# A change to a kernel

A Trainium2 kernel in Tile for eight cores. Each change is traced through the code before it is run; then its result is given, and at the end why.

## The inputs

From the reference program:

~~~python
kernel_name = 'mk_seq_preln_d1_jaxref_r4_40e712'
~~~

The reference program's inputs, by name, type and shape, before any split over the cores:

~~~text
L0_attn_x: bfloat16 [8, 512, 256]
L0_attn_ln1_w: bfloat16 [256]
L0_attn_ln1_b: bfloat16 [256]
L0_attn_q_w: bfloat16 [64, 256]
L0_attn_q_b: bfloat16 [64]
L0_attn_k_w: bfloat16 [64, 256]
L0_attn_k_b: bfloat16 [64]
L0_attn_v_w: bfloat16 [256, 256]
L0_attn_v_b: bfloat16 [256]
L0_attn_o_w: bfloat16 [256, 256]
L0_attn_o_b: bfloat16 [256]
L0_attn_ln2_w: bfloat16 [256]
L0_attn_ln2_b: bfloat16 [256]
L0_attn_f1_w: bfloat16 [1024, 256]
L0_attn_f1_b: bfloat16 [1024]
L0_attn_f2_w: bfloat16 [256, 1024]
L0_attn_f2_b: bfloat16 [256]
L0_ffn_W_fc: bfloat16 [1024, 256]
L0_ffn_ln_w: bfloat16 [1024]
L0_ffn_ln_b: bfloat16 [1024]
L0_ffn_W_proj: bfloat16 [256, 1024]
~~~

## The kernel

This version passes the check below. Lines that stand in the diff are not repeated here, as marked.

~~~python
import concourse.bass as bass
# ... lines 2 to 8 stand in the diff
ALU = mybir.AluOpType
AX = mybir.AxisListType
# ... lines 11 to 25 stand in the diff
        tc.tile_pool(name="ptr", bufs=2, space=PSUM) as ptr,
# ... lines 27 to 326 stand in the diff
~~~

## The check

Each version is built for the chip and then run in the instruction-level simulator with its race detector on. The run must end, and the outputs must be finite and agree with the reference within bounds. A version can fail by a data race, a semaphore race, a deadlock, NaN or inf, wrong values, a read of memory that it has not written, or a refusal by the build. The simulator fills memory that was never written with NaN and refuses most reads of bytes that still belong to an earlier tile. Tile gives a tile its slot at its first write; tiles of one tag take their slots in the order in which the code first writes them, while other ready work may be reordered; a deadlock over slots is found when the kernel is built.

## Change 1, to the kernel above

~~~diff
--- before.py
+++ after.py
@@ -2,7 +2,6 @@
 import concourse.tile as tile
 from concourse import mybir
 from concourse.masks import make_identity
-from concourse.kernels.custom_comms.mesh import tile_mesh_allgather_device
 FP = mybir.dt.float32
 BF = mybir.dt.bfloat16
 ACT = mybir.ActivationFunctionType
@@ -11,15 +10,20 @@
 PSUM = bass.MemoryType.PSUM
 GROUP = [list(range(8))]
 EPS = 1e-5
+CORES = ("core_a", "core_b", "hbm")
 def input_shard_spec():
-    return {"L0_attn_x": (("core_a", "core_b", "hbm"), None, None)}
+    return {
+        "L0_attn_x": (CORES, None, None),
+        "L0_attn_f1_w": (CORES, None),
+        "L0_attn_f1_b": (CORES,),
+        "L0_attn_f2_w": (None, CORES),
+        "L0_ffn_W_fc": (CORES, None),
+        "L0_ffn_W_proj": (None, CORES),
+        "L0_ffn_ln_w": (CORES,),
+        "L0_ffn_ln_b": (CORES,),
+    }
 def kernel(tc, ins, outs):
     nc = tc.nc
-    out = outs[0]
-    x = ins["L0_attn_x"]
-    g = lambda n: ins["L0_attn_" + n]
-    wfc, wpj = ins["L0_ffn_W_fc"], ins["L0_ffn_W_proj"]
-    lnw, lnb = ins["L0_ffn_ln_w"], ins["L0_ffn_ln_b"]
     with (
         tc.tile_pool(name="const", bufs=1) as cp,
         tc.tile_pool(name="work", bufs=2) as wp,
@@ -27,300 +31,358 @@
         tc.tile_pool(name="pmm", bufs=4, space=PSUM) as pmm,
         tc.tile_pool(name="psm", bufs=2, space=PSUM) as psm,
     ):
-        xs = cp.tile([128, 4, 256], BF, name="xs")
-        xsrc = x[0, :, :].rearrange("(c p) d -> p c d", p=128)
-        nc.sync.dma_start(xs[:, 0:2, :], xsrc[:, 0:2, :])
-        nc.scalar.dma_start(xs[:, 2:4, :], xsrc[:, 2:4, :])
-        qk = cp.tile([128, 256], BF, name="qk")
-        nc.sync.dma_start(qk[0:64, :], g("q_w")[:, :])
-        nc.scalar.dma_start(qk[64:128, :], g("k_w")[:, :])
-        vw = cp.tile([128, 2, 256], BF, name="vw")
-        nc.sync.dma_start(vw[:], g("v_w")[:, :].rearrange("(k p) d -> p k d", p=128))
-        ow = cp.tile([128, 2, 256], BF, name="ow")
-        nc.scalar.dma_start(ow[:], g("o_w")[:, :].rearrange("(k p) d -> p k d", p=128))
-        vecs = cp.tile([48, 128], BF, name="vecs")
-        nc.vector.memset(vecs[:], 0.0)
-        def vload(r, v, n):
-            nc.gpsimd.dma_start(vecs[r:r + n, :], v[:].rearrange("(k p) -> k p", k=n))
-        qkb = cp.tile([1, 128], BF, name="qkb")
-        vload(0, g("ln1_w"), 2)
-        vload(2, g("ln1_b"), 2)
-        nc.gpsimd.dma_start(qkb[0:1, 0:64], g("q_b")[:].unsqueeze(0))
-        nc.gpsimd.dma_start(qkb[0:1, 64:128], g("k_b")[:].unsqueeze(0))
-        vload(5, g("v_b"), 2)
-        vload(7, g("ln2_w"), 2)
-        vload(9, g("ln2_b"), 2)
-        vload(11, g("f1_b"), 8)
-        f1n = cp.tile([128, 8, 256], BF, name="f1n")
-        nc.sync.dma_start(f1n[:], g("f1_w")[:, :].rearrange("(k p) d -> p k d", p=128))
-        f2n = cp.tile([128, 2, 1024], BF, name="f2n")
-        nc.sync.dma_start(f2n[:], g("f2_w")[:, :].rearrange("(k p) d -> p k d", p=128))
-        fcn = cp.tile([128, 8, 256], BF, name="fcn")
-        nc.sync.dma_start(fcn[:], wfc[:, :].rearrange("(k p) d -> p k d", p=128))
-        pjn = cp.tile([128, 2, 1024], BF, name="pjn")
-        nc.sync.dma_start(pjn[:], wpj[:, :].rearrange("(k p) d -> p k d", p=128))
-        vload(19, lnw, 8)
-        vload(27, lnb, 8)
-        obr = cp.tile([128, 256], BF, name="obr")
-        nc.scalar.dma_start(obr[:], g("o_b")[:].unsqueeze(0).to_broadcast([128, 256]))
-        f2br = cp.tile([128, 256], BF, name="f2br")
-        nc.scalar.dma_start(f2br[:], g("f2_b")[:].unsqueeze(0).to_broadcast([128, 256]))
-        ident = cp.tile([128, 128], BF, name="ident")
-        make_identity(nc, ident[:])
-        mask = cp.tile([128, 128], BF, name="mask")
-        nc.gpsimd.memset(mask[:], 1.0)
-        nc.gpsimd.affine_select(out=mask[:], in_=mask[:], compare_op=ALU.is_ge, fill=0.0, base=0,
-                                pattern=[[1, 128]], channel_multiplier=-1)
-        nhalf = cp.tile([128, 4], FP, name="nhalf")
-        nc.vector.memset(nhalf[:], -0.5)
-        ones = cp.tile([128, 256], BF, name="ones")
-        nc.vector.memset(ones[:], 1.0)
-        vT = cp.tile([128, 48], FP, name="vT")
-        vTb = cp.tile([128, 48], BF, name="vTb")
-        pv = ptr.tile([128, 48], BF, name="pv", tag="tr")
-        nc.tensor.transpose(pv[:], vecs[:], ident[0:48, 0:48])
-        nc.vector.tensor_copy(vT[:], pv[:])
-        nc.vector.tensor_copy(vTb[:], pv[:])
+        body(tc, nc, ins, outs, cp, wp, ptr, pmm, psm)
+def body(tc, nc, ins, outs, cp, wp, ptr, pmm, psm):
+    out = outs[0]
+    x = ins["L0_attn_x"]
+    g = lambda n: ins["L0_attn_" + n]
+    V, S, G, T = nc.vector, nc.scalar, nc.gpsimd, nc.tensor
+    ident = cp.tile([128, 128], BF, name="ident")
+    make_identity(nc, ident[:])
+    nhalf = cp.tile([128, 4], FP, name="nhalf")
+    V.memset(nhalf[:], -0.5)
+    ones = cp.tile([128, 128], BF, name="ones")
+    V.memset(ones[:], 1.0)
+    onesf = cp.tile([128, 128], FP, name="onesf")
+    V.memset(onesf[:], 1.0)
+    epsr = cp.tile([1, 1], FP, name="epsr")
+    V.memset(epsr[:], 1e-6)
+    vt = cp.tile([128, 4, 257], BF, name="vt")
+    V.memset(vt[:, :, 256:257], 1.0)
+    xs = cp.tile([128, 4, 256], BF, name="xs")
+    xsrc = x[0, :, :].rearrange("(c p) d -> p c d", p=128)
+    nc.sync.dma_start(xs[:, 0, :], xsrc[:, 0, :])
+    nc.sync.dma_start(xs[:, 1, :], xsrc[:, 1, :])
+    qk = cp.tile([128, 256], BF, name="qk")
+    nc.sync.dma_start(qk[0:64, :], g("q_w")[:, :])
+    nc.sync.dma_start(qk[64:128, :], g("k_w")[:, :])
+    ow = cp.tile([128, 2, 256], BF, name="ow")
+    nc.sync.dma_start(ow[:], g("o_w")[:, :].rearrange("(k p) d -> p k d", p=128))
+    vw = cp.tile([128, 2, 256], BF, name="vw")
+    nc.sync.dma_start(vw[:], g("v_w")[:, :].rearrange("(k p) d -> p k d", p=128))
+    nc.sync.dma_start(xs[:, 2:4, :], xsrc[:, 2:4, :])
+    fpn = cp.tile([128, 2, 256], BF, name="fpn")
+    nc.sync.dma_start(fpn[:, 0, :], ins["L0_ffn_W_fc"][:, :])
+    nc.sync.dma_start(fpn[:, 1, :].rearrange("p (k h) -> p k h", k=2),
+                      ins["L0_ffn_W_proj"][:, :].rearrange("(k p) h -> p k h", p=128))
+    f1n = cp.tile([128, 256], BF, name="f1n")
+    nc.sync.dma_start(f1n[:], g("f1_w")[:, :])
+    f2n = cp.tile([128, 2, 128], BF, name="f2n")
+    nc.sync.dma_start(f2n[:], g("f2_w")[:, :].rearrange("(k p) h -> p k h", p=128))
+    obr = cp.tile([128, 256], BF, name="obr")
+    nc.sync.dma_start(obr[:], g("o_b")[:].unsqueeze(0).to_broadcast([128, 256]))
+    va = cp.tile([128, 7], BF, name="va")
+    def col(t, i, v, n, eng):
+        eng.dma_start(t[:, i:i + n], v[:].rearrange("(k p) -> p k", k=n))
+    with nc.allow_non_contiguous_dma(reason="vector columns"):
+        col(va, 0, g("ln1_w"), 2, nc.gpsimd)
+        col(va, 2, g("ln1_b"), 2, nc.gpsimd)
+        col(va, 4, g("v_b"), 2, nc.gpsimd)
+        nc.gpsimd.dma_start(va[0:64, 6:7], g("q_b")[:].unsqueeze(1))
+        nc.gpsimd.dma_start(va[64:128, 6:7], g("k_b")[:].unsqueeze(1))
+        vb = cp.tile([128, 7], BF, name="vb")
+        col(vb, 0, g("ln2_w"), 2, nc.sync)
+        col(vb, 2, g("ln2_b"), 2, nc.sync)
+        col(vb, 4, g("f1_b"), 1, nc.sync)
+        col(vb, 5, ins["L0_ffn_ln_w"], 1, nc.sync)
+        col(vb, 6, ins["L0_ffn_ln_b"], 1, nc.sync)
+    f2br = cp.tile([128, 256], BF, name="f2br")
+    nc.sync.dma_start(f2br[:], g("f2_b")[:].unsqueeze(0).to_broadcast([128, 256]))
+    mask = cp.tile([128, 128], BF, name="mask")
+    G.memset(mask[:], 1.0)
+    G.affine_select(out=mask[:], in_=mask[:], compare_op=ALU.is_ge, fill=0.0, base=0,
+                    pattern=[[1, 128]], channel_multiplier=-1)
+    gs = cp.tile([128, 2], FP, name="gs")
+    gr = cp.tile([128, 8, 2], FP, name="gr")
+    m1 = cp.tile([128, 514], BF, name="m1")
+    w12 = cp.tile([128, 8, 514], BF, name="w12")
+    m2 = cp.tile([128, 520], BF, name="m2")
+    w34 = cp.tile([128, 8, 520], BF, name="w34")
+    o = [cp.tile([128, 256], BF, name=f"o{c}") for c in range(4)]
+    every = [cp.tile([128, 8, 256], BF, name=f"every{c}") for c in range(4)]
+    with tc.collective(replica_groups=GROUP, sems=7,
+                       shared_outs=[gr[:], w12[:], w34[:]] + [e[:] for e in every]) as cc:
+        def bcast(i, dst, src):
+            inc = cc.remote_dma_broadcast_einops(dst, src, remote_sem=cc.sems[i], repeat="R p f -> S p R f")
+            cc.wait_inc(cc.sems[i], inc, acquire=[dst])
+        def stats(src):
+            st = wp.tile([128, 6], FP, name="st", bufs=4)
+            mv = wp.tile([128, 2], FP, name="mv", bufs=6)
+            V.bn_stats(st[:], src)
+            V.bn_aggr(mv[:], st[:])
+            return mv
+        def rstd(var, aff):
+            n = len(aff)
+            t = wp.tile([128, n], FP, name=f"rin{n}", bufs=4)
+            for i, (m_, a_) in enumerate(aff):
+                V.tensor_scalar(t[:, i:i + 1], var, m_, a_, ALU.mult, ALU.add)
+            r = wp.tile([128, n], FP, name=f"rs{n}", bufs=6)
+            G.tensor_tensor(r[:], t[:], nhalf[:, 0:n], ALU.pow)
+            return r
+        def transp(src, dst, copy):
+            p = ptr.tile([128, 2, 128], BF, name="p", tag="tr")
+            for k in range(2):
+                T.transpose(p[:, k, :], src[:, k * 128:(k + 1) * 128], ident[:])
+            copy(dst, p[:])
+        vcopy = V.tensor_copy
+        scopy = S.copy
         qkT = cp.tile([128, 2, 128], BF, name="qkT")
-        p = ptr.tile([128, 2, 128], BF, name="p", tag="tr")
-        for k in range(2):
-            nc.tensor.transpose(p[:, k, :], qk[:, k * 128:(k + 1) * 128], ident[:])
-        nc.scalar.copy(qkT[:], p[:])
+        qkTw = cp.tile([128, 2, 128], BF, name="qkTw")
         woT = cp.tile([128, 2, 256], BF, name="woT")
-        p = ptr.tile([128, 2, 256], BF, name="p", tag="tr")
-        for k in range(2):
-            for m in range(2):
-                nc.tensor.transpose(p[:, k, m * 128:(m + 1) * 128], ow[:, m, k * 128:(k + 1) * 128], ident[:])
-        nc.scalar.copy(woT[:], p[:])
         wvo = cp.tile([128, 2, 256], BF, name="wvo")
-        pw = pmm.tile([128, 2, 256], FP, name="pw", tag="mm")
-        for d in range(2):
-            for k in range(2):
-                nc.tensor.matmul(pw[:, d, :], vw[:, k, d * 128:(d + 1) * 128], woT[:, k, :], start=k == 0, stop=k == 1)
-        nc.scalar.copy(wvo[:], pw[:])
+        wvow = cp.tile([128, 2, 256], BF, name="wvow")
         vbo = cp.tile([1, 256], BF, name="vbo")
-        pb = psm.tile([1, 256], FP, name="pb", tag="sm")
-        for k in range(2):
-            nc.tensor.matmul(pb[:], vTb[:, 5 + k:6 + k], woT[:, k, :], start=k == 0, stop=k == 1)
-        nc.scalar.copy(vbo[:], pb[:])
-        def rstd(var_in, n, nm, aff):
-            t = wp.tile([128, n, len(aff)], FP, name="rin" + nm)
-            for i, (m_, a_) in enumerate(aff):
-                nc.vector.tensor_scalar(t[:, :, i], var_in, m_, a_, ALU.mult, ALU.add)
-            r = wp.tile([128, n, len(aff)], FP, name="rs" + nm)
-            nc.gpsimd.tensor_tensor(r[:].rearrange("p a b -> p (a b)"), t[:].rearrange("p a b -> p (a b)"),
-                                    nhalf[:, 0:n * len(aff)], ALU.pow)
-            return r
+        vaf = cp.tile([128, 7], FP, name="vaf")
+        qkb = cp.tile([128, 2], FP, name="qkb")
+        def prep_qk():
+            p = ptr.tile([128, 2, 128], BF, name="p", tag="tr")
+            for k in range(2):
+                T.transpose(p[:, k, :], qk[:, k * 128:(k + 1) * 128], ident[:])
+            scopy(qkT[:], p[:])
+            vcopy(vaf[:], va[:])
+            for k in range(2):
+                V.tensor_scalar(qkTw[:, k, :], qkT[:, k, :], vaf[:, k:k + 1], None, ALU.mult)
+            pb = psm.tile([128, 1], FP, name="pb", tag="sm")
+            for k in range(2):
+                T.matmul(pb[:], qkT[:, k, :], va[:, 2 + k:3 + k], start=k == 0, stop=k == 1)
+            V.tensor_tensor(qkb[:, 0:1], pb[:], vaf[:, 6:7], ALU.add)
+            V.tensor_scalar(qkb[:, 1:2], qkb[:, 0:1], 1.0, None, ALU.add)
+        def prep_vo():
+            for k in range(2):
+                p = ptr.tile([128, 2, 128], BF, name="p", tag="tr")
+                for m in range(2):
+                    T.transpose(p[:, m, :], ow[:, m, k * 128:(k + 1) * 128], ident[:])
+                (scopy if k == 0 else vcopy)(woT[:, k, :].rearrange("p (m f) -> p m f", m=2), p[:])
+            pw = pmm.tile([128, 2, 256], FP, name="pw", tag="mm")
+            for d in range(2):
+                for k in range(2):
+                    T.matmul(pw[:, d, :], vw[:, k, d * 128:(d + 1) * 128], woT[:, k, :], start=k == 0, stop=k == 1)
+            scopy(wvo[:], pw[:])
+            for d in range(2):
+                V.tensor_scalar(wvow[:, d, :], wvo[:, d, :], vaf[:, d:d + 1], None, ALU.mult)
+            pb = psm.tile([1, 256], FP, name="pb", tag="sm")
+            for k in range(2):
+                T.matmul(pb[:], va[:, 4 + k:5 + k], woT[:, k, :], start=k == 0, stop=False)
+            for k in range(2):
+                T.matmul(pb[:], va[:, 2 + k:3 + k], wvo[:, k, :], start=False, stop=k == 1)
+            scopy(vbo[:], pb[:])
+        xn = cp.tile([128, 4, 256], BF, name="xn")
         y0 = cp.tile([128, 4, 256], BF, name="y0")
-        xn = cp.tile([128, 4, 256], BF, name="xn")
-        xnT = cp.tile([128, 2, 512], BF, name="xnT")
-        phi = cp.tile([64, 2, 512], BF, name="phi")
-        vt = cp.tile([128, 4, 257], BF, name="vt")
-        nc.vector.memset(vt[:, :, 256:257], 1.0)
+        xf = cp.tile([128, 4, 256], BF, name="xf")
         y1 = cp.tile([128, 4, 256], FP, name="y1")
         res = cp.tile([128, 4, 256], FP, name="res")
         hn = cp.tile([128, 4, 256], BF, name="hn")
-        hnT = cp.tile([128, 2, 512], BF, name="hnT")
         x1 = cp.tile([128, 4, 256], FP, name="x1")
         zn = cp.tile([128, 4, 256], BF, name="zn")
-        znT = cp.tile([128, 2, 512], BF, name="znT")
-        def stats(src, h, nm):
-            mv = wp.tile([128, 2, 2], FP, name="mv" + nm)
+        xnT = [cp.tile([128, 2, 128], BF, name=f"xnT{c}") for c in range(4)]
+        hnT = [cp.tile([128, 2, 256], BF, name=f"hnT{c}") for c in range(2)]
+        znT = [cp.tile([128, 2, 256], BF, name=f"znT{c}") for c in range(2)]
+        phq = [cp.tile([64, 128], BF, name=f"phq{c}") for c in range(4)]
+        phk = [cp.tile([64, 128], BF, name=f"phk{c}") for c in range(4)]
+        g1 = [cp.tile([128, 8, 256], BF, name=f"g1{c}") for c in range(2)]
+        g2 = [cp.tile([128, 8, 256], BF, name=f"g2{c}") for c in range(2)]
+        g2s = [cp.tile([128, 8, 256], BF, name=f"g2s{c}") for c in range(2)]
+        def front_ln(c):
+            mv = stats(xs[:, c, :])
+            r = rstd(mv[:, 1:2], [(1.0, EPS), (1.0 + EPS, EPS * EPS)])
+            V.tensor_scalar(xn[:, c, :], xs[:, c, :], mv[:, 0:1], r[:, 1:2], ALU.subtract, ALU.mult)
+            V.tensor_scalar(y0[:, c, :], xs[:, c, :], mv[:, 0:1], r[:, 0:1], ALU.subtract, ALU.mult)
+        def front_t(c):
+            transp(xn[:, c, :], xnT[c][:], scopy)
+        def front_qk(c):
+            pq = pmm.tile([128, 128], FP, name="pq", tag="mm")
+            for k in range(2):
+                T.matmul(pq[:], qkTw[:, k, :], xnT[c][:, k, :], start=k == 0, stop=k == 1)
+            e = wp.tile([128, 128], BF, name="e")
+            S.activation(e[:], pq[:], ACT.Exp, bias=qkb[:, 0:1])
+            V.tensor_scalar(e[:], e[:], 1.0, None, ALU.min)
+            V.scalar_tensor_tensor(phq[c][:], pq[0:64, :], qkb[0:64, 1:2], e[0:64, :], ALU.add, ALU.max)
+            V.scalar_tensor_tensor(phk[c][:], pq[64:128, :], qkb[64:128, 1:2], e[64:128, :], ALU.add, ALU.max)
+        def front_v(c):
+            pv = pmm.tile([128, 256], FP, name="pv", tag="mm")
+            for k in range(2):
+                T.matmul(pv[:], xnT[c][:, k, :], wvow[:, k, :], start=k == 0, stop=False)
+            T.matmul(pv[:], ones[0:1, 0:128], vbo[:], start=False, stop=True)
+            scopy(vt[:, c, 0:256], pv[:])
+        def adds(c):
+            G.tensor_tensor(y0[:, c, :], y0[:, c, :], obr[:], ALU.add)
+            G.tensor_tensor(xf[:, c, :], xs[:, c, :], f2br[:], ALU.add)
+        def attn(c):
+            ps = pmm.tile([128, 4, 128], FP, name="ps", tag="mm")
+            sc = wp.tile([128, 4, 128], BF, name="sc")
+            for j in range(c + 1):
+                T.matmul(ps[:, j, :], phk[j][:], phq[c][:], start=True, stop=True)
+            V.tensor_tensor(sc[:, c, :], ps[:, c, :], mask[:], ALU.mult)
+            if c:
+                scopy(sc[:, 0:c, :], ps[:, 0:c, :])
+            pa = pmm.tile([128, 257], FP, name="pa", tag="mm")
+            for j in range(c + 1):
+                T.matmul(pa[:], sc[:, j, :], vt[:, j, :], start=j == 0, stop=j == c)
+            den = wp.tile([128, 1], FP, name="den")
+            V.tensor_scalar(den[:], pa[:, 256:257], 1e-6, None, ALU.add)
+            rd = wp.tile([128, 1], FP, name="rd")
+            V.reciprocal(rd[:], den[:])
+            V.scalar_tensor_tensor(y1[:, c, :], pa[:, 0:256], rd[:], y0[:, c, :], ALU.mult, ALU.add)
+        def ln2(c):
+            mv = stats(y1[:, c, :])
+            r = rstd(mv[:, 1:2], [(1.0, EPS)])
+            G.tensor_tensor(res[:, c, :], xf[:, c, :], y1[:, c, :], ALU.add)
+            V.tensor_scalar(hn[:, c, :], y1[:, c, :], mv[:, 0:1], r[:, 0:1], ALU.subtract, ALU.mult)
+            transp(hn[:, c, :], hnT[c // 2][:, :, (c % 2) * 128:(c % 2 + 1) * 128], scopy)
+        vbf = cp.tile([128, 7], FP, name="vbf")
+        def gamma_send():
+            V.tensor_reduce(gs[:], fpn[:], axis=AX.X, op=ALU.add, apply_absolute_value=True)
+            bcast(0, gr[:], gs[:])
+        def prep_f12():
+            vcopy(vbf[:], vb[:])
+            p = ptr.tile([128, 2, 128], BF, name="p", tag="tr")
+            for k in range(2):
+                T.transpose(p[:, k, :], f1n[:, k * 128:(k + 1) * 128], ident[:])
+            f1u = wp.tile([128, 2, 128], BF, name="f1u")
+            scopy(f1u[:], p[:])
+            for k in range(2):
+                V.tensor_scalar(m1[:, k * 128:(k + 1) * 128], f1u[:, k, :], vbf[:, k:k + 1], None, ALU.mult)
+            pb = psm.tile([128, 1], FP, name="pb", tag="sm")
+            for k in range(2):
+                T.matmul(pb[:], f1u[:, k, :], vb[:, 2 + k:3 + k], start=k == 0, stop=k == 1)
+            V.tensor_tensor(m1[:, 512:514].bitcast(FP), pb[:], vbf[:, 4:5], ALU.add)
+            p = ptr.tile([128, 2, 128], BF, name="p", tag="tr")
+            for m in range(2):
+                T.transpose(p[:, m, :], f2n[:, m, :], ident[:])
+            scopy(m1[:, 256:512].rearrange("p (m f) -> p m f", m=2), p[:])
+            bcast(1, w12[:], m1[:])
+        def prep_q():
+            gt = wp.tile([128, 2], FP, name="gt")
+            V.tensor_reduce(gt[:], gr[:].rearrange("p r a -> p a r"), axis=AX.X, op=ALU.add)
+            pg = psm.tile([128, 2], FP, name="pg", tag="sm")
+            T.matmul(pg[:], onesf[:], gt[:], start=True, stop=True)
+            th = wp.tile([128, 2, 2], FP, name="th")
+            n = 0.5 / (1024 * 256)
+            V.tensor_scalar(th[:, 0, :], pg[:], n, 0.5e-6, ALU.mult, ALU.add)
+            V.tensor_scalar(th[:, 1, :], pg[:], -n, -0.5e-6, ALU.mult, ALU.add)
+            a = wp.tile([128, 2, 256], BF, name="a")
+            q = wp.tile([128, 2, 256], BF, name="q")
             for i in range(2):
-                st = wp.tile([128, 6], FP, name="st" + nm, bufs=4)
-                nc.vector.bn_stats(st[:], src[:, 2 * h + i, :])
-                nc.vector.bn_aggr(mv[:, i, :], st[:])
-            return mv
-        def transp(src, dst, h, wcol, bcol):
-            for k in range(2):
-                p = ptr.tile([128, 256], BF, name="p", tag="tr")
-                for i in range(2):
-                    nc.tensor.transpose(p[:, i * 128:(i + 1) * 128], src[:, 2 * h + i, k * 128:(k + 1) * 128], ident[:])
-                d = dst[:, k, h * 256:(h + 1) * 256]
-                if wcol is None:
-                    (nc.vector.tensor_copy if k == 0 else nc.scalar.copy)(d, p[:])
-                elif k == 0:
-                    nc.vector.tensor_scalar(d, p[:], vT[:, wcol + k:wcol + k + 1], vT[:, bcol + k:bcol + k + 1], ALU.mult, ALU.add)
-                else:
-                    nc.scalar.activation(d, p[:], ACT.Identity, bias=vT[:, bcol + k:bcol + k + 1], scale=vT[:, wcol + k:wcol + k + 1])
-        def front(h):
-            mv = stats(xs, h, "0")
-            r = rstd(mv[:, :, 1], 2, "0", [(1.0, EPS), (1.0 + EPS, EPS * EPS)])
-            for i in range(2):
-                c = 2 * h + i
-                nc.vector.tensor_scalar(xn[:, c, :], xs[:, c, :], mv[:, i, 0:1], r[:, i, 1:2], ALU.subtract, ALU.mult)
-            transp(xn, xnT, h, 0, 2)
-            for i in range(2):
-                c = 2 * h + i
-                nc.vector.tensor_scalar(y0[:, c, :], xs[:, c, :], mv[:, i, 0:1], r[:, i, 0:1], ALU.subtract, ALU.mult)
-                nc.gpsimd.tensor_tensor(y0[:, c, :], y0[:, c, :], obr[:], ALU.add)
-            hs = slice(h * 256, (h + 1) * 256)
-            pq = pmm.tile([64, 2, 256], FP, name="pq", tag="mm")
-            for j in range(2):
-                for k in range(2):
-                    nc.tensor.matmul(pq[:, j, :], qkT[:, k, j * 64:(j + 1) * 64], xnT[:, k, hs], start=k == 0, stop=False)
-                nc.tensor.matmul(pq[:, j, :], qkb[:, j * 64:(j + 1) * 64], ones[0:1, 0:256], start=False, stop=True)
-            e = wp.tile([64, 2, 256], BF, name="e")
-            nc.scalar.activation(e[:], pq[:], ACT.Exp)
-            nc.vector.tensor_scalar(e[:], e[:], 1.0, None, ALU.min)
-            nc.vector.scalar_tensor_tensor(phi[:, :, hs], pq[:], 1.0, e[:], ALU.add, ALU.max)
-            for i in range(2):
-                c = 2 * h + i
-                pvv = pmm.tile([128, 256], FP, name="pvv", tag="mm")
-                for k in range(2):
-                    nc.tensor.matmul(pvv[:], xnT[:, k, c * 128:(c + 1) * 128], wvo[:, k, :], start=k == 0, stop=False)
-                nc.tensor.matmul(pvv[:], ones[0:1, 0:128], vbo[:], start=False, stop=True)
-                nc.scalar.copy(vt[:, c, 0:256], pvv[:])
-        sc = cp.tile([128, 4, 512], BF, name="sc")
-        def attn(h):
-            hs = slice(h * 256, (h + 1) * 256)
-            for j in range(2 * h + 2):
-                q0 = max(j * 128, h * 256)
-                n = (h + 1) * 256 - q0
-                ps = pmm.tile([128, 256], FP, name="ps", tag="mm")
-                nc.tensor.matmul(ps[:, 0:n], phi[:, 1, j * 128:(j + 1) * 128], phi[:, 0, q0:q0 + n], start=True, stop=True)
-                if j >= 2 * h:
-                    nc.vector.tensor_tensor(sc[:, j, q0:q0 + 128], ps[:, 0:128], mask[:], ALU.mult)
-                    if n > 128:
-                        nc.scalar.copy(sc[:, j, q0 + 128:q0 + n], ps[:, 128:n])
-                else:
-                    nc.scalar.copy(sc[:, j, q0:q0 + n], ps[:, 0:n])
-            for i in range(2):
-                c = 2 * h + i
-                pa = pmm.tile([128, 257], FP, name="pa", tag="mm")
-                for j in range(c + 1):
-                    nc.tensor.matmul(pa[:], sc[:, j, c * 128:(c + 1) * 128], vt[:, j, :], start=j == 0, stop=j == c)
-                den = wp.tile([128, 1], FP, name="den")
-                nc.vector.tensor_scalar(den[:], pa[:, 256:257], 1e-6, None, ALU.add)
-                rd = wp.tile([128, 1], FP, name="rd")
-                nc.vector.reciprocal(rd[:], den[:])
-                nc.vector.scalar_tensor_tensor(y1[:, c, :], pa[:, 0:256], rd[:], y0[:, c, :], ALU.mult, ALU.add)
-                nc.gpsimd.tensor_tensor(res[:, c, :], xs[:, c, :], f2br[:], ALU.add)
-                nc.gpsimd.tensor_tensor(res[:, c, :], res[:, c, :], y1[:, c, :], ALU.add)
-            mv = stats(y1, h, "1")
-            r = rstd(mv[:, :, 1], 2, "1", [(1.0, EPS)])
-            for i in range(2):
-                c = 2 * h + i
-                nc.vector.tensor_scalar(hn[:, c, :], y1[:, c, :], mv[:, i, 0:1], r[:, i, 0:1], ALU.subtract, ALU.mult)
-            transp(hn, hnT, h, 7, 9)
-        g1 = cp.tile([128, 8, 512], BF, name="g1")
-        g2 = cp.tile([128, 8, 512], BF, name="g2")
-        g2s = cp.tile([128, 8, 512], BF, name="g2s")
-        f1T = cp.tile([128, 2, 1024], BF, name="f1T")
-        f2T = cp.tile([128, 8, 256], BF, name="f2T")
-        fcT = cp.tile([128, 2, 1024], BF, name="fcT")
-        pjT = cp.tile([128, 8, 257], BF, name="pjT")
-        def rows_T(dst, src):
-            for k in range(2):
-                p = ptr.tile([128, 1024], BF, name="p", tag="tr")
-                for b in range(8):
-                    nc.tensor.transpose(p[:, b * 128:(b + 1) * 128], src[:, b, k * 128:(k + 1) * 128], ident[:])
-                nc.scalar.copy(dst[:, k, :], p[:])
-        def cols_T(dst, src, scale_col=None):
-            for b2 in range(2):
-                p = ptr.tile([128, 4, 256], BF, name="p", tag="tr")
-                for b in range(4):
-                    hb = b2 * 4 + b
-                    for m in range(2):
-                        nc.tensor.transpose(p[:, b, m * 128:(m + 1) * 128], src[:, m, hb * 128:(hb + 1) * 128], ident[:])
-                nc.scalar.copy(dst[:, b2 * 4:(b2 + 1) * 4, 0:256], p[:])
-        def quant(src, nm):
-            s = wp.tile([128, 1], FP, name="qs" + nm)
-            flat = src[:].rearrange("p a b -> p (a b)")
-            nc.vector.tensor_reduce(s[:], flat, axis=AX.X, op=ALU.add, apply_absolute_value=True)
-            sb_ = wp.tile([128, 1], BF, name="qb" + nm)
-            onesf = wp.tile([128, 128], FP, name="onesf" + nm)
-            nc.vector.memset(onesf[:], 1.0)
-            pg = psm.tile([128, 1], FP, name="pg", tag="sm")
-            nc.tensor.matmul(pg[:], onesf[:], s[:], start=True, stop=True)
-            t = wp.tile([128, 2], FP, name="qt" + nm)
-            n = 1.0 / (1024 * 256)
-            nc.vector.tensor_scalar(t[:, 0:1], pg[:], 0.5 * n, 0.5e-6, ALU.mult, ALU.add)
-            nc.vector.tensor_scalar(t[:, 1:2], pg[:], -0.5 * n, -0.5e-6, ALU.mult, ALU.add)
-            a = wp.tile([128, 2048], BF, name="qa" + nm)
-            nc.vector.tensor_scalar(a[:], flat, t[:, 1:2], None, ALU.is_lt)
-            q = wp.tile(list(src.shape), BF, name="qq" + nm)
-            nc.vector.scalar_tensor_tensor(q[:].rearrange("p a b -> p (a b)"), flat, t[:, 0:1], a[:], ALU.is_gt, ALU.subtract)
-            return q
-        def ffn1(h):
-            hs = slice(h * 256, (h + 1) * 256)
+                V.tensor_scalar(a[:, i, :], fpn[:, i, :], th[:, 1, i:i + 1], None, ALU.is_lt)
+                V.scalar_tensor_tensor(q[:, i, :], fpn[:, i, :], th[:, 0, i:i + 1], a[:, i, :], ALU.is_gt, ALU.subtract)
+            p = ptr.tile([128, 2, 128], BF, name="p", tag="tr")
+            for k in range(2):
+                T.transpose(p[:, k, :], q[:, 0, k * 128:(k + 1) * 128], ident[:])
+            scopy(m2[:, 0:256].rearrange("p (m f) -> p m f", m=2), p[:])
+            p = ptr.tile([128, 2, 128], BF, name="p", tag="tr")
+            for m in range(2):
+                T.transpose(p[:, m, :], q[:, 1, m * 128:(m + 1) * 128], ident[:])
+            pu = wp.tile([128, 2, 128], BF, name="pu")
+            scopy(pu[:], p[:])
+            V.tensor_scalar(m2[:, 256:512].rearrange("p (m f) -> p m f", m=2), pu[:], vbf[:, 5:6], None, ALU.mult)
+            pc = psm.tile([128, 2, 2], FP, name="pc", tag="sm")
+            for m in range(2):
+                T.matmul(pc[:, m, :], pu[:, m, :], vb[:, 5:7], start=True, stop=True)
+            vcopy(m2[:, 512:520].bitcast(FP), pc[:].rearrange("p a b -> p (a b)"))
+            bcast(2, w34[:], m2[:])
+        csr = cp.tile([128, 256], FP, name="csr")
+        lbr = cp.tile([128, 256], FP, name="lbr")
+        identf = cp.tile([128, 128], FP, name="identf")
+        vcopy(identf[:], ident[:])
+        def rows():
+            ct = wp.tile([128, 4], FP, name="ct")
+            V.tensor_reduce(ct[:], w34[:, :, 512:520].bitcast(FP).rearrange("p r a -> p a r"), axis=AX.X, op=ALU.add)
+            pr = psm.tile([128, 2, 2, 128], FP, name="pr", tag="sm")
+            for t in range(2):
+                for m in range(2):
+                    T.matmul(pr[:, t, m, :], ct[:, 2 * m + t:2 * m + t + 1].to_broadcast([128, 128]), identf[:],
+                             start=True, stop=True)
+            vcopy(csr[:], pr[:, 0, :, :].rearrange("p a b -> p (a b)"))
+            vcopy(lbr[:], pr[:, 1, :, :].rearrange("p a b -> p (a b)"))
+        def ffn1_up(h):
             for b in range(8):
                 p = pmm.tile([128, 256], FP, name="pf", tag="mm")
                 for k in range(2):
-                    nc.tensor.matmul(p[:], f1T[:, k, b * 128:(b + 1) * 128], hnT[:, k, hs], start=k == 0, stop=k == 1)
-                nc.scalar.activation(g1[:, b, hs], p[:], ACT.Gelu, bias=vT[:, 11 + b:12 + b])
-            for i in range(2):
-                c = 2 * h + i
-                p = pmm.tile([128, 256], FP, name="pf2", tag="mm")
-                for b in range(8):
-                    nc.tensor.matmul(p[:], g1[:, b, c * 128:(c + 1) * 128], f2T[:, b, :], start=b == 0, stop=b == 7)
-                nc.vector.tensor_tensor(x1[:, c, :], p[:], res[:, c, :], ALU.add)
-            mv = stats(x1, h, "2")
-            r = rstd(mv[:, :, 1], 2, "2", [(1.0, EPS)])
-            for i in range(2):
-                c = 2 * h + i
-                nc.vector.tensor_scalar(zn[:, c, :], x1[:, c, :], mv[:, i, 0:1], r[:, i, 0:1], ALU.subtract, ALU.mult)
-            transp(zn, znT, h, None, None)
-        o = cp.tile([128, 4, 256], BF, name="o")
-        csr = cp.tile([128, 256], FP, name="csr")
-        lbr = cp.tile([128, 256], FP, name="lbr")
-        def ffn2(h):
-            hs = slice(h * 256, (h + 1) * 256)
+                    T.matmul(p[:], w12[:, b, k * 128:(k + 1) * 128], hnT[h][:, k, :], start=k == 0, stop=k == 1)
+                S.activation(g1[h][:, b, :], p[:], ACT.Gelu, bias=w12[:, b, 512:514].bitcast(FP))
+        def ffn1_down(c):
+            h, cs = c // 2, slice((c % 2) * 128, (c % 2 + 1) * 128)
+            p = pmm.tile([128, 256], FP, name="pf2", tag="mm")
+            for b in range(8):
+                T.matmul(p[:], g1[h][:, b, cs], w12[:, b, 256:512], start=b == 0, stop=b == 7)
+            V.tensor_tensor(x1[:, c, :], p[:], res[:, c, :], ALU.add)
+            mv = stats(x1[:, c, :])
+            r = rstd(mv[:, 1:2], [(1.0, EPS)])
+            V.tensor_scalar(zn[:, c, :], x1[:, c, :], mv[:, 0:1], r[:, 0:1], ALU.subtract, ALU.mult)
+            transp(zn[:, c, :], znT[h][:, :, cs], vcopy)
+            G.tensor_tensor(x1[:, c, :], x1[:, c, :], lbr[:], ALU.add)
+        def ffn2_up(h):
             for b in range(0, 8, 2):
                 p = pmm.tile([128, 2, 256], FP, name="pg", tag="mm")
                 for bb in range(2):
                     for k in range(2):
-                        nc.tensor.matmul(p[:, bb, :], fcT[:, k, (b + bb) * 128:(b + bb + 1) * 128], znT[:, k, hs], start=k == 0, stop=k == 1)
-                nc.scalar.activation(g2[:, b:b + 2, hs], p[:], ACT.Gelu)
-                nc.vector.tensor_tensor(g2s[:, b:b + 2, hs], g2[:, b:b + 2, hs], g2[:, b:b + 2, hs], ALU.mult)
-            for i in range(2):
-                c = 2 * h + i
-                cs = slice(c * 128, (c + 1) * 128)
-                p = pmm.tile([128, 258], FP, name="pp", tag="mm")
-                for b in range(8):
-                    nc.tensor.matmul(p[:, 0:257], g2[:, b, cs], pjT[:, b, :], start=b == 0, stop=b == 7)
-                psq = psm.tile([128, 1], FP, name="psq", tag="sm")
-                for b in range(8):
-                    nc.tensor.matmul(psq[:], g2s[:, b, cs], ones[:, 0:1], start=b == 0, stop=b == 7)
-                mu = wp.tile([128, 2], FP, name="mu")
-                nc.vector.tensor_scalar(mu[:, 0:1], p[:, 256:257], -1.0 / 1024, None, ALU.mult)
-                m2 = wp.tile([128, 2], FP, name="m2")
-                nc.vector.tensor_tensor(m2[:, 0:1], mu[:, 0:1], mu[:, 0:1], ALU.mult)
-                nc.vector.scalar_tensor_tensor(m2[:, 1:2], psq[:], 1.0 / 1024, m2[:, 0:1], ALU.mult, ALU.subtract)
-                nc.vector.tensor_scalar(m2[:, 0:1], m2[:, 1:2], 0.0, EPS, ALU.max, ALU.add)
-                rr = wp.tile([128, 1], FP, name="rr")
-                nc.gpsimd.tensor_tensor(rr[:], m2[:, 0:1], nhalf[:, 0:1], ALU.pow)
-                t = wp.tile([128, 256], FP, name="t")
-                nc.vector.scalar_tensor_tensor(t[:], csr[:], mu[:, 0:1], p[:, 0:256], ALU.mult, ALU.add)
-                nc.vector.scalar_tensor_tensor(o[:, c, :], t[:], rr[:], x1[:, c, :], ALU.mult, ALU.add)
-        front(0)
-        front(1)
+                        T.matmul(p[:, bb, :], w34[:, b + bb, k * 128:(k + 1) * 128], znT[h][:, k, :], start=k == 0, stop=k == 1)
+                S.activation(g2[h][:, b:b + 2, :], p[:], ACT.Gelu)
+                V.tensor_tensor(g2s[h][:, b:b + 2, :], g2[h][:, b:b + 2, :], g2[h][:, b:b + 2, :], ALU.mult)
+        def ffn2_down(c):
+            h, cs = c // 2, slice((c % 2) * 128, (c % 2 + 1) * 128)
+            psq = psm.tile([128, 2], FP, name="psq", tag="sm")
+            for b in range(8):
+                T.matmul(psq[:, 0:1], g2[h][:, b, cs], ones[:, 0:1], start=b == 0, stop=b == 7)
+            for b in range(8):
+                T.matmul(psq[:, 1:2], g2s[h][:, b, cs], ones[:, 0:1], start=b == 0, stop=b == 7)
+            p = pmm.tile([128, 256], FP, name="pp", tag="mm")
+            for b in range(8):
+                T.matmul(p[:], g2[h][:, b, cs], w34[:, b, 256:512], start=b == 0, stop=b == 7)
+            mu = wp.tile([128, 1], FP, name="mu")
+            V.tensor_scalar(mu[:], psq[:, 0:1], -1.0 / 1024, None, ALU.mult)
+            q2 = wp.tile([128, 3], FP, name="q2")
+            V.tensor_tensor(q2[:, 0:1], mu[:], mu[:], ALU.mult)
+            V.scalar_tensor_tensor(q2[:, 1:2], psq[:, 1:2], 1.0 / 1024, q2[:, 0:1], ALU.mult, ALU.subtract)
+            V.tensor_scalar(q2[:, 2:3], q2[:, 1:2], 0.0, EPS, ALU.max, ALU.add)
+            rr = wp.tile([128, 1], FP, name="rr")
+            G.tensor_tensor(rr[:], q2[:, 2:3], nhalf[:, 0:1], ALU.pow)
+            t = wp.tile([128, 256], FP, name="t")
+            V.scalar_tensor_tensor(t[:], csr[:], mu[:], p[:], ALU.mult, ALU.add)
+            V.scalar_tensor_tensor(o[c][:], t[:], rr[:], x1[:, c, :], ALU.mult, ALU.add)
+            bcast(3 + c, every[c][:], o[c][:])
+            nc.sync.dma_start(out[:, c * 128:(c + 1) * 128, :].rearrange("r p d -> p r d"), every[c][:])
+        front_ln(0)
+        prep_qk()
+        front_ln(1)
+        front_t(0)
+        front_qk(0)
+        prep_vo()
+        front_t(1)
+        front_qk(1)
+        front_v(0)
+        adds(0)
         attn(0)
-        rows_T(f1T, f1n)
-        cols_T(f2T, f2n)
+        front_ln(2)
+        front_v(1)
+        gamma_send()
+        adds(1)
         attn(1)
-        fcq = quant(fcn, "f")
-        rows_T(fcT, fcq)
-        pjq = quant(pjn, "p")
-        cols_T(pjT, pjq)
-        pr = psm.tile([128, 256], FP, name="pr", tag="sm")
-        for b in range(8):
-            nc.tensor.matmul(pr[:], vTb[:, 27 + b:28 + b].to_broadcast([128, 128]), pjT[:, b, 0:256], start=b == 0, stop=b == 7)
-        nc.vector.tensor_copy(lbr[:], pr[:])
-        for b in range(8):
-            nc.vector.tensor_scalar(pjT[:, b, 0:256], pjT[:, b, 0:256], vT[:, 19 + b:20 + b], None, ALU.mult)
-        nc.vector.memset(pjT[:, :, 256:257], 1.0)
-        pr = psm.tile([128, 256], FP, name="pr", tag="sm")
-        for b in range(8):
-            nc.tensor.matmul(pr[:], ones[:, 0:128], pjT[:, b, 0:256], start=b == 0, stop=b == 7)
-        nc.vector.tensor_copy(csr[:], pr[:])
-        ffn1(0)
-        ffn1(1)
+        front_ln(3)
+        front_t(2)
+        front_qk(2)
+        ln2(0)
+        prep_f12()
+        front_v(2)
+        adds(2)
+        front_t(3)
+        front_qk(3)
+        ln2(1)
+        attn(2)
+        front_v(3)
+        adds(3)
+        prep_q()
+        ln2(2)
+        attn(3)
+        ln2(3)
+        ffn1_up(0)
+        ffn1_up(1)
+        ffn1_down(0)
+        ffn1_down(1)
+        rows()
+        ffn1_down(2)
+        ffn1_down(3)
+        ffn2_up(0)
+        ffn2_up(1)
         for c in range(4):
-            nc.gpsimd.tensor_tensor(x1[:, c, :], x1[:, c, :], lbr[:], ALU.add)
-        ffn2(0)
-        ffn2(1)
-        every = cp.tile([128, 8, 1024], BF, name="every")
-        tile_mesh_allgather_device(tc, every[:], o[:].rearrange("p a b -> p (a b)"), "R p f -> S p R f", replica_groups=GROUP)
-        nc.sync.dma_start(out[:, :, :].rearrange("r (c p) d -> p r c d", p=128),
-                          every[:].rearrange("p r (c d) -> p r c d", c=4))
+            ffn2_down(c)
~~~

### Trace

1. Hunks, in order.
 - Hunk 1 drops the `tile_mesh_allgather_device` import.
 - Hunk 2 adds `CORES` and shards the f1, f2, fc, proj weights and three vectors over eight cores.
 - Hunk 3 moves the work into `body`: new loads (`va`, `vb`, `fpn`, `f1n`, `f2n`), a `tc.collective` with seven semaphores, shared `gr`, `w12`, `w34`, `every0..3`, per-chunk functions, tags `tr`/`mm`/`sm`, rows `csr`/`lbr`, and a new call order at the end.

2. Sharded shapes. 1024/8 = 128 rows of f1 and fc, and 128 columns of f2 and proj. `f1n` is [128,256], `f2n` is [128,2,128], and `fpn[:, 1, :]` viewed as k=2, h=128 is 256 columns. `f1_b`, `ln_w`, `ln_b` are 128 long, so `col(..., 1, ...)` fills one column each. The shapes agree.

3. Are `va` and `vb` complete before the whole-tile copies? `va` gets columns 0-1, 2-3, 4-5, then column 6 in halves 0:64 and 64:128. `vb` gets 0-1, 2-3, 4, 5, 6. All seven columns are written before `vcopy(vaf[:], va[:])` in `prep_qk` and `vcopy(vbf[:], vb[:])` in `prep_f12`. `vaf` is then read by `prep_vo`, called after `prep_qk`; `vbf` is read by `prep_q`, called after `prep_f12`. Closed by the call order.

4. PSUM space. The pools are `ptr` 2, `pmm` 4, `psm` 2: eight banks, all there are. The largest tiles are `ps` [128,4,128] fp32 = 2048 bytes, `pw` 2048, `pr` [128,2,2,128] = 2048, `pg` of `ffn2_up` 2048, and `pa` 257*4 = 1028. Each fits one bank.

5. Do accumulation groups clear each other in one bank? `psq[:, 0:1]` runs b=0..7 to its end, then `psq[:, 1:2]` starts. The Trainium skill page on PSUM says a starting matmul clears bits, not data, over the bank. The first group is already complete, so its data stays. `pw` runs d=0 fully, then d=1. In `prep_vo`, `pb` is one group of four with a single start. `pc`, `pr` and `ps` are single-matmul groups on disjoint columns. No sum is lost.

6. Operand legality. `phk[c]` is written on partitions 0-63 from `pq[64:128, :]`, `qkb[64:128, 1:2]` and `e[64:128, :]`; the SBUF inputs both start at partition 64 and only one tensor input is in PSUM. `m1[:, 512:514].bitcast(FP)` starts at byte 1024 of a 1028-byte row, and for `w12[:, b, ...]` the offset is b*1028+1024, a multiple of 4. `m2[:, 512:520]` holds four fp32 values, row 1040 bytes. GpSimd instructions (among them `adds`, `pow`, the `res` add in `ln2` and the `x1` add) take SBUF tiles only. Aligned and legal.

7. Front and attention order. `attn(0)` reads `phk0`, `phq0`, `vt[:,0]`, `y0[:,0]`: `front_qk(0)`, `front_v(0)`, `adds(0)` precede it. `attn(1)` is preceded by `front_qk(1)`, `front_v(1)`, `adds(1)`. `attn(2)` follows `front_v(2)` and `adds(2)`; `attn(3)` follows `front_v(3)` and `adds(3)`. Column 256 of `vt` is set by `V.memset(vt[:, :, 256:257], 1.0)`. In `attn(3)`, `sc[:, 3]` comes from the mask product and `sc[:, 0:3]` from the copy, so j=0..3 are all written. Each `ln2(c)` follows `attn(c)` and `adds(c)`, so `y1` and `xf` exist.

8. Collective messages. `m1` is filled in 0:256, 512:514 and 256:512 before `bcast(1, ...)`. `m2` is filled in 0:256, 256:512, 512:520 before `bcast(2, ...)`. `gs` is reduced from both halves of `fpn`. Semaphore indices are 0, 1, 2 and 3+c up to 6: seven, one message each, with `sems=7`. Each wait carries `acquire=[dst]`. No index is shared. The interior of the collective helper is not printed.

9. Constants of the second feed-forward. `lbr` and `csr` are `cp.tile` allocations, unlike `vt` with no memset. Their only writers are in `rows()`: `vcopy(csr[:], ...)` and `vcopy(lbr[:], ...)`. `csr` is read only in `ffn2_down`. Where is `lbr` read? The last line of `ffn1_down` is `G.tensor_tensor(x1[:, c, :], x1[:, c, :], lbr[:], ALU.add)`.

10. Running the tail: `ffn1_up(0)`, `ffn1_up(1)`, `ffn1_down(0)`, `ffn1_down(1)`, `rows()`, `ffn1_down(2)`, `ffn1_down(3)`. For c=0, the add that reads `lbr` is issued before any instruction that writes `lbr`. For c=1 the same. For c=2 and c=3 the write stands ahead. Could the scheduler move `rows()` forward? Dependencies are recorded in the order in which the code writes accesses: the read at c=0 has no earlier writer to wait for, and the later `vcopy(lbr[:], ...)` is a write after that read, so it is ordered behind it. Reordering of ready work cannot turn this round.

11. The former kernel had the four adds of `lbr` after both `ffn1` calls, with `nc.vector.tensor_copy(lbr[:], pr[:])` earlier, so the fill preceded every read there. The new code puts the add inside `ffn1_down` and `rows()` between chunks 1 and 2. Bytes of `lbr` are thus consumed while unwritten, and the tile has had no first write to give it a slot. Chunks 0 and 1 of `x1` would carry whatever lies there into `o`.

12. Remaining places. `csr` is written before `ffn2_down(0)`. `identf` is filled before `rows()`. `zn` and `znT` take `x1` before the `lbr` add, matching the former order. `g2s` is written in `ffn2_up` before `ffn2_down`. These hold.

13. Weighing. One fault is certain on every schedule: `ffn1_down(0)` and `ffn1_down(1)` read `lbr` before its first write in `rows()`. A NaN in the outputs would be a consequence of the same read, met later; the read itself comes first. The forecast is a failure by a read of memory that was never written.

Verdict before the run: it reads memory that it has not written, or goes out of bounds (chance of passing: 4 in 100).

### Result

The version produced NaN or inf.

~~~text
concourse.bass_interp.WorkerFailure: Worker process crashed during simulation: 4 (exit code 1), 5 (exit code 1), 6 (exit code 1)
Worker 4 raised bass_rust.NonfiniteError: m1_163 has 1 nan elements, 0.0015199416342412452%
(The other workers' errors are in this exception's `raised`, and on stderr.)
~~~

## Trying a fix

Worker 4 reports one NaN in `m1_163`; the errors of 5 and 6 are not shown. One in 65792 is 0.00152%, and 128*514 is 65792: the whole bf16 tile. Its last two columns are written by `V.tensor_tensor(m1[:, 512:514].bitcast(FP), ...)`, so one of them holds the low 16 bits of an fp32 number. Those bits may spell a bf16 NaN, and `bcast(1, w12[:], m1[:])` reads them as bf16. One repair is to send finite bf16 values without losing much of the bias's precision: a rounded part and a remainder, added after arrival. `m2[:, 512:520]` has the same slip. Steps 9 to 11 also found `lbr` read before `rows()` fills it; moving that call ahead of `ffn1_down(0)` mends this.

~~~diff
--- before.py
+++ after.py
@@ -246,5 +246,8 @@
             for k in range(2):
                 T.matmul(pb[:], f1u[:, k, :], vb[:, 2 + k:3 + k], start=k == 0, stop=k == 1)
-            V.tensor_tensor(m1[:, 512:514].bitcast(FP), pb[:], vbf[:, 4:5], ALU.add)
+            f1c = wp.tile([128, 1], FP, name="f1c")
+            V.tensor_tensor(f1c[:], pb[:], vbf[:, 4:5], ALU.add)
+            vcopy(m1[:, 512:513], f1c[:])
+            V.tensor_tensor(m1[:, 513:514], f1c[:], m1[:, 512:513], ALU.subtract)
             p = ptr.tile([128, 2, 128], BF, name="p", tag="tr")
             for m in range(2):
@@ -279,5 +282,6 @@
             for m in range(2):
                 T.matmul(pc[:, m, :], pu[:, m, :], vb[:, 5:7], start=True, stop=True)
-            vcopy(m2[:, 512:520].bitcast(FP), pc[:].rearrange("p a b -> p (a b)"))
+            vcopy(m2[:, 512:516], pc[:].rearrange("p a b -> p (a b)"))
+            V.tensor_tensor(m2[:, 516:520], pc[:].rearrange("p a b -> p (a b)"), m2[:, 512:516], ALU.subtract)
             bcast(2, w34[:], m2[:])
         csr = cp.tile([128, 256], FP, name="csr")
@@ -287,5 +291,7 @@
         def rows():
             ct = wp.tile([128, 4], FP, name="ct")
-            V.tensor_reduce(ct[:], w34[:, :, 512:520].bitcast(FP).rearrange("p r a -> p a r"), axis=AX.X, op=ALU.add)
+            ch = wp.tile([128, 8], FP, name="ch")
+            V.tensor_reduce(ch[:], w34[:, :, 512:520].rearrange("p r a -> p a r"), axis=AX.X, op=ALU.add)
+            V.tensor_tensor(ct[:], ch[:, 0:4], ch[:, 4:8], ALU.add)
             pr = psm.tile([128, 2, 2, 128], FP, name="pr", tag="sm")
             for t in range(2):
@@ -296,9 +302,11 @@
             vcopy(lbr[:], pr[:, 1, :, :].rearrange("p a b -> p (a b)"))
         def ffn1_up(h):
+            b1 = wp.tile([128, 8, 1], FP, name="b1")
+            V.tensor_tensor(b1[:], w12[:, :, 512:513], w12[:, :, 513:514], ALU.add)
             for b in range(8):
                 p = pmm.tile([128, 256], FP, name="pf", tag="mm")
                 for k in range(2):
                     T.matmul(p[:], w12[:, b, k * 128:(k + 1) * 128], hnT[h][:, k, :], start=k == 0, stop=k == 1)
-                S.activation(g1[h][:, b, :], p[:], ACT.Gelu, bias=w12[:, b, 512:514].bitcast(FP))
+                S.activation(g1[h][:, b, :], p[:], ACT.Gelu, bias=b1[:, b, :])
         def ffn1_down(c):
             h, cs = c // 2, slice((c % 2) * 128, (c % 2 + 1) * 128)
@@ -378,7 +386,7 @@
         ffn1_up(0)
         ffn1_up(1)
+        rows()
         ffn1_down(0)
         ffn1_down(1)
-        rows()
         ffn1_down(2)
         ffn1_down(3)
~~~

Every element sent is now a real bf16 number, and the two parts restore each constant to about 16 bits. Message sizes, semaphore counts and PSUM tiles stay as they were. The new SBUF tiles `f1c`, `ch` and `b1` take few bytes. `rows()` needs only `w34` and `identf`, both available at its new place, so `lbr` is written before all four adds. What remains is a fault in the unprinted collective helper or in the error bounds that the early stop hid. Chance of passing: 82 in 100.

The patched version passed the check.

The run confirms that the patched version is accepted; it was not run on a chip. For the packed constants the two-part sum takes away the bit pattern that stopped the run, at the price of fp32 exactness. These hunks only satisfy the check, while the move of `rows()` mends a fault that a chip would meet. Not every element sent is a bf16 number, as the try says: `gs` is still sent, as fp32 under its own FP type. Moving `rows()` cures the early `lbr` read, but puts `ffn1_down` of chunks 0 and 1 behind the read of `w34`, the destination of `bcast(2, ...)`, in the code; a loop of the four adds after `rows()` would avoid that. Neither the `m2` hunks nor the move was tested alone.

## Why change 1 failed

The finiteness check judges a sent tile under its BF16 type, so each half of a packed fp32 number must be finite as BF16. The run bears this out for the message, though no run separates the tile's type from the operand's. The error names the tile and not the instruction; the send is the only reader of `m1` in the code. For random bits a low half is a NaN or inf once in 256 values, and nearly always a NaN. Before the change the weights were loaded whole on each core, and only the finished BF16 result was gathered.

On a chip the message's NaN does no harm and only the checker objects: the matmuls use columns 0 to 511, and the bias is read back through `bitcast(FP)`. The separate `lbr` fault is not part of this failure.

The trace in hindsight. The forecast missed the cause: it named the unwritten `lbr`, while the run stopped on `m1`. Step 13's forecast, that the run fails by the `lbr` read, is false: `prep_f12` and its send precede `ffn1_down(0)` in the code. Its sentence that ties a NaN to that read looks only at the outputs; the NaN of the run arose without `lbr`. Steps 6 and 8 held the lines but tested only alignment and coverage, never the fp32 bits under a BF16 name. Step 8 rested on the unprinted helper.

The order in steps 9 and 10 stands. How the checker would report that read is not run, though the build did not refuse it.

To carry over. When a change packs an fp32 value into a BF16 tile by `bitcast` and then sends the whole tile under its BF16 type, check whether the finiteness check will read the fp32 low halves as BF16 NaN or inf.
